# A change to a kernel

A Trainium2 kernel in raw Bass. Each change is traced through the code before it is run; then its result is given, and at the end why.

## The inputs

The reference program's inputs, by name, type and shape:

~~~text
x: float32 [8, 100, 2048]
ctx_4096: float32 [8, 722, 2048]
g_xattn: float32 [1]
g_ffn: float32 [1]
L0_ffn_qweight: int32 [2048, 1536]
L0_ffn_weight_scale: float32 [2048, 1]
L0_ffn_weight_zero_point: float32 [2048, 1]
L0_ffn_bias: float32 [2048]
~~~

## The kernel

This version passes the check below. Parts that the changes do not touch are left out, as marked.

~~~python
from contextlib import ExitStack
import concourse.bass as bass
from concourse import mybir
F32 = mybir.dt.float32
F32R = mybir.dt.float32r
F16 = mybir.dt.float16
I32 = mybir.dt.int32
U16 = mybir.dt.uint16
ALU = mybir.AluOpType
ACT = mybir.ActivationFunctionType
AX = mybir.AxisListType
EPS = 1e-5
X_SCALE = 256.0
BIAS16 = 1024 + 32
def flamingo_block(nc, x, ctx_in, g_xattn, g_ffn, qweight, wscale, wzero, wbias, out):
    B, R, D = x.shape
    K = ctx_in.shape[1]
    N, WP = qweight.shape
    P = 128
    CH = D // P
    GW = K // 2
    assert K % 2 == 0 and GW <= 512 and R <= P
    ROWS = [P, P, GW - 2 * P] * 2
    FIRST = [0, P, 2 * P, GW, GW + P, GW + 2 * P]
    NT = len(ROWS)
    NCH = D // 512
    G4 = D // 4
    LAST = B - 1
    RING = 5
    HALVED = 5
    PAIRS = 3
    ORDER = [0, 1, 2, 5, 3, 4]
    LAST_ORDER = [0, 1, 5, 3, 2, 4]
    AHEAD = 3
    MW = GW + GW % 2
    NB = N // 512
    MT = -(-B * R // P)
    MROWS = [min(P, B * R - m * P) for m in range(MT)]
    RT = 4
    EARLY = (LAST * R) // P
    TAIL = MROWS[-1]
    STRIPS = P // 32
    assert TAIL <= 32 and CH % STRIPS == 0 and EARLY == MT - 2
    with ExitStack() as stack:
        def sb(name, shape, dt=F32):
            return stack.enter_context(nc.sbuf_tensor(name, shape, dt))
        def psum(name, shape):
            return stack.enter_context(nc.psum_tensor(name, shape, F32))
        def sem(name):
            return stack.enter_context(nc.semaphore(name))
        x1_dram = nc.dram_tensor("x1_scratch", (B, R, D), F32, kind="Internal").ap()
        rows_dram = nc.dram_tensor("rows_scratch", (B * R, D), F32, kind="Internal").ap()
        rs_dram = nc.dram_tensor("rs_scratch", (B * R, 1), F32, kind="Internal").ap()
        x1_rows = x1_dram.rearrange("b r d -> (b r) d")
        out_rows = out.rearrange("b r n -> (b r) n")
        raw = sb("raw", [P, 2, NT, D])
        xT_tail = sb("xT_tail", [P, 2, CH, 32], F16)
        with ExitStack() as attention:
            qT = attention.enter_context(nc.sbuf_tensor("qT", [P, 2, CH, R], F32R))
            khi, klo = (attention.enter_context(nc.sbuf_tensor(name, [P, RING, MW], F32R)) for name in ("khi", "klo"))
        consts = sb("consts", [P, 3, D])
        sb("consts_rest", [P, 736])
        assert 3 * D + 736 >= 2 * CH * R + 2 * RING * MW + 32
        xa = sb("xa", [P, D])
        xres = [sb(f"xres{k}", [P, D]) for k in range(2)]
        E = sb("E", [P, 2, GW])
        ph = sb("ph", [P, 2, HALVED, R], F32R)
        pT = sb("pT", [P, R])
        ident = sb("ident", [P, P])
        ident16 = sb("ident16", [P, P], F16)
        fold = sb("fold", [P, 32])
        fold_r = sb("fold_r", [P, 32], F32R)
        stats = sb("stats", [P, 2, NCH, 6])
        mr = sb("mr", [P, 2, 2])
        ln = sb("ln", [P, 2, 4])
        half = sb("half", [P, 1])
        soft = sb("soft", [P, 2, 4])
        shift = sb("shift", [P, 2])
        rsum = sb("rsum", [P, 2])
        rneg = sb("rneg", [P, 2])
        rs_all = sb("rs_all", [P, MT])
        gates = sb("gates", [P, 2])
        scale = sb("scale", [P, 2])
        tg = sb("tg", [P, 3])
        with ExitStack() as attention:
            vhi, vlo = (attention.enter_context(nc.sbuf_tensor(name, [P, PAIRS, D], F32R)) for name in ("vhi", "vlo"))
        with ExitStack() as ahead:
            parts_hi, parts_lo = (ahead.enter_context(nc.sbuf_tensor(name, [P, 512], F32R)) for name in ("parts_hi", "parts_lo"))
        late = sb("late", [P, 2 * PAIRS, D])
        def region(par, t, n=1):
            return raw[:, par, t:t + n, :].rearrange("p t d -> p (t d)")
        wraw = [region(0, 2 * k)[:, 0:WP].bitcast(I32) for k in range(2)]
        unp = [region(0, 1)[:, k * 1024:(k + 1) * 1024].bitcast(U16).rearrange("p (j g) -> p j g", j=4) for k in range(2)]
        WT = [region(0, 4, 2).bitcast(F16).rearrange("p (c n) -> p c n", c=CH),
              region(1, 3, 2).bitcast(F16).rearrange("p (c n) -> p c n", c=CH)]
        wn = [xa[:, k * 1024:(k + 1) * 1024].bitcast(F16) for k in range(2)]
        scB, bB, cB = (consts[:, k, :] for k in range(3))
        xrow = [xa[:, :], region(1, 2), late[:, 2, :]]
        XROW = [(0, 0), (0, 1), (1, 0), (0, 2), (2, 0), (1, 1), (0, 3)]
        xT = [b.bitcast(F16).rearrange("p (h c r) -> p h c r", h=2, c=CH)
              for b in (region(0, 3), region(1, 0), region(1, 1), late[:, 4, :], region(1, 5), xres[LAST % 2][:, :])] + [xT_tail]
        x1t = [late[:, 3, k * 512:(k + 1) * 512] for k in range(4)]
        ot = [late[:, 5, k * 512:(k + 1) * 512] for k in range(4)]
        S = psum("S", [P, 2, 512])
        S0 = psum("S0", [P, 2, 512])
        pv = [psum(f"pv{n}", [P, 512]) for n in range(2)] + [S0[:, n, :] for n in range(2)]
        T = [psum(f"T{k}", [P, 512]) for k in range(2)] + pv[0:2]
        ACC = [S[:, 0, :], S[:, 1, :]] + [b[:, :] for b in pv[0:2]] + pv[2:]
        NA = len(ACC)
        s_raw = [[sem(f"s_raw{p}{t}") for t in range(NT)] for p in range(2)]
        s_first = [[[sem(f"s_first{b}{g}{c}") for c in range(NCH)] for g in range(2)] for b in range(2)]
        s_xa0 = [sem(f"s_xa0{c}") for c in range(NCH)]
        s_xa = sem("s_xa")
        s_xres = [sem(f"s_xres{k}") for k in range(2)]
        s_gate = sem("s_gate")
        s_x1out = [sem(f"s_x1out{k}") for k in range(2)]
        s_rsout = sem("s_rsout")
        s_rsin = [sem(f"s_rsin{k}") for k in range(2)]
        s_w = [sem(f"s_w{k}") for k in range(2)]
        s_rowsout = sem("s_rowsout")
        s_xrow = [sem(f"s_xrow{k}") for k in range(3)]
        s_scB, s_bB, s_cB = sem("s_scB"), sem("s_bB"), sem("s_cB")
        s_x1t = [sem(f"s_x1t{k}") for k in range(4)]
        s_out = [sem(f"s_out{k}") for k in range(4)]
        s_id0 = sem("s_id0")
        s_id = sem("s_id")
        s_half = sem("s_half")
# ... lines 128 to 148 left out
        s_q = sem("s_q")
        s_shift = sem("s_shift")
        s_phi = sem("s_phi")
        s_vhi = sem("s_vhi")
        s_vlo = sem("s_vlo")
        s_vused = sem("s_vused")
        s_rows = sem("s_rows")
        s_rs = sem("s_rs")
# ... lines 157 to 175 left out
        FILL = {}
        fills = [0] * len(T)
        def fill(kind, i, n, first=0):
            for f in range(first, first + n):
                k = f % 4 if kind == "S" or kind == "q" and i < 2 else f % 2
                FILL[kind, i, f] = k, fills[k]
                fills[k] += 1
# ... lines 183 to 207 left out
        fill("W", RT + 3, 2)
        def bank(kind, i, f):
            return FILL[kind, i, f]
        def w_tiles_after(nb, m):
            if m == 4 and nb + 2 < NB:
                return [(nb + 2) * RT]
            if m < RT - 1 and 1 <= nb < NB - 1:
                return [(nb + 1) * RT + m + 1]
            return []
        def tile(j):
            nb, p = divmod(j, MT)
            return nb, p if nb < NB - 1 or p < MT - 2 else 2 * MT - 3 - p
        def batches_for(m):
            return -(-min(B * R, (m + 1) * P) // R)
        def halved(b):
            return HALVED if b < LAST else PAIRS
        def lo_made(eng, b, t):
            eng.wait_ge(s_vlo, b * HALVED + t + 1)
        def x1_stored(eng, n):
            for k in range(2):
                eng.wait_ge(s_x1out[k], 16 * len(range(k, n, 2)))
        block = stack.enter_context(nc.Block())
        @block.sync
        def _(sp):
            def load_ctx(b, t):
                sp.dma_start(raw[0:ROWS[t], b % 2, t, :], ctx_in[b, FIRST[t]:FIRST[t] + ROWS[t], :]).then_inc(s_raw[b % 2][t], 16)
            def used(b, t):
                if t < halved(b):
                    lo_made(sp, b, t)
                    if b == 0:
                        sp.wait_ge(s_scores, 1)
                else:
                    sp.wait_ge(s_pvt, b + 1)
            def next_x(b):
                k, u = bank("q", b - 1, 3)
                sp.wait_ge(s_turned[k], u + 1)
                sp.dma_start(xa[0:R, :], x[b]).then_inc(s_xa, 16)
            def next_xres(i):
                if i >= 2:
                    sp.wait_ge(s_rowsout, 16 * (i - 1))
                sp.dma_start(xres[i % 2][0:R, :], x[i]).then_inc(s_xres[i % 2], 16)
            def x1_out(i):
                sp.wait_ge(s_x1, i * NCH + NCH)
                sp.dma_start(x1_dram[i], xres[i % 2][0:R, :]).then_inc(s_x1out[i % 2], 16)
            def rows_out(i):
                sp.wait_ge(s_rows, i + 1)
                src = xres[i % 2 if i < LAST else 1 - i % 2]
                sp.dma_start(rows_dram[i * R:(i + 1) * R, :], src[0:R, :]).then_inc(s_rowsout, 16)
            def piece(c):
                return slice(c * 512, (c + 1) * 512)
            for c in (0, 2):
                sp.dma_start(xa[0:R, piece(c)], x[0, :, piece(c)]).then_inc(s_xa0[c], 16)
            def context_pieces(b):
                for g in range(2):
                    for c in range(NCH):
                        for t in range(3 * g, 3 * g + 3):
                            sp.dma_start(raw[0:ROWS[t], b, t, piece(c)],
                                         ctx_in[b, FIRST[t]:FIRST[t] + ROWS[t], piece(c)]).then_inc(s_first[b][g][c], 16)
            context_pieces(0)
            next_x(1)
# ... lines 268 to 286 left out
            def load_w(n):
                if n >= 2:
                    sp.wait_ge(s_u, n - 1)
                sp.dma_start(wraw[n % 2], qweight[n * P:(n + 1) * P, :]).then_inc(s_w[n % 2], 16)
            def load_rows(m):
                if m == 0:
                    k, u = bank("q", LAST, 3)
                    sp.wait_ge(s_turned[k], u + 1)
                elif m == 4:
                    sp.wait_ge(s_pv, B * NCH)
                elif XROW[m][1]:
                    k, u = bank("x", XROW.index((XROW[m][0], XROW[m][1] - 1)), 3)
                    sp.wait_ge(s_turned[k], u + 1)
                sp.wait_ge(s_rowsout, 16 * batches_for(m))
                k, u = XROW[m]
                sp.dma_start(xrow[k][0:MROWS[m], :], rows_dram[m * P:m * P + MROWS[m], :]).then_inc(s_xrow[k], 16)
            def load_x1(j):
                nb, m = tile(j)
                r = MROWS[m]
                if j == 0:
                    x1_stored(sp, LAST)
                if nb == 0 and m == EARLY:
                    x1_stored(sp, B)
                if j >= 4:
                    sp.wait_ge(s_o, j - 3)
                sp.dma_start(x1t[j % 4][0:r, :], x1_rows[m * P:m * P + r, nb * 512:(nb + 1) * 512]).then_inc(s_x1t[j % 4], 16)
# ... lines 313 to 332 left out
            load_w(RT)
            rows_out(LAST - 1)
            load_rows(3)
            load_w(RT + 1)
            load_rows(4)
            load_w(RT + 2)
            x1_out(LAST)
            for j in range(2):
                load_x1(j)
            sp.wait_ge(s_rsout, 16 * LAST)
            sp.dma_start(rs_all[:, 0:EARLY], rs_dram[0:EARLY * P, :].rearrange("(m p) o -> p (m o)", p=P),
                         allow_slow_non_contiguous=True).then_inc(s_rsin[0], 16)
            rows_out(LAST)
            for j in range(2, 4):
                load_x1(j)
            load_w(RT + 3)
            load_rows(5)
            load_rows(6)
            sp.wait_ge(s_rsout, 16 * B)
            for k in range(EARLY, MT):
                sp.dma_start(rs_all[0:MROWS[k], k:k + 1], rs_dram[k * P:k * P + MROWS[k], :],
                             allow_slow_non_contiguous=True).then_inc(s_rsin[1], 16)
            for j in range(NB * MT - 1):
                    nb, m = tile(j)
                    r = MROWS[m]
                    sp.wait_ge(s_o, j + 1)
                    sp.dma_start(out_rows[m * P:m * P + r, nb * 512:(nb + 1) * 512], ot[j % 4][0:r, :]).then_inc(s_out[j % 4], 16)
                    if j + 4 < NB * MT:
                        load_x1(j + 4)
                    if nb == 0 and m in (1, 3):
                        load_w(2 * RT + m // 2)
                    for n in w_tiles_after(nb, m):
# ... lines 365 to 368 left out
            for h in range(2):
                sp.wait_ge(s_o, j + 1 + h)
                sp.dma_start(out_rows[m * P:m * P + MROWS[m], nb * 512 + 256 * h:nb * 512 + 256 * h + 256],
                             ot[j % 4][0:MROWS[m], 256 * h:256 * h + 256]).then_inc(s_last, 16)
            for k in range(4):
                sp.wait_ge(s_out[k], 16 * len(range(k, NB * MT - 1, 4)))
            sp.wait_ge(s_last, 32)
        @block.gpsimd
        def _(pool):
# ... lines 378 to 391 left out
            def rstd(k, b):
                q = done[0]
                done[0] += 1
                vt, y0, a, c = (ln[0:R, k, i:i + 1] for i in range(4))
                to = X_SCALE if k else 1.0
                dst = mr[0:R, k, 1:2] if k or b >= 2 else scale[0:R, b:b + 1]
                pool.wait_ge(s_aggr[k], b + 1)
                pool.tensor_scalar(vt, mr[0:R, k, 1:2], EPS, None, ALU.add).then_inc(s_var, 1)
                pool.wait_ge(s_var, q + 1)
                pool.tensor_tensor(y0, vt, half[0:R, :], ALU.pow).then_inc(s_pow, 1)
                pool.wait_ge(s_pow, q + 1)
                pool.tensor_tensor(a, y0, y0, ALU.mult).then_inc(s_nt, 1)
                pool.wait_ge(s_nt, q * 4 + 1)
                pool.tensor_tensor(a, a, vt, ALU.mult).then_inc(s_nt, 1)
                pool.wait_ge(s_nt, q * 4 + 2)
                pool.tensor_scalar(c, a, -0.5 * to, 1.5 * to, ALU.mult, ALU.add).then_inc(s_nt, 1)
                pool.wait_ge(s_nt, q * 4 + 3)
                pool.tensor_tensor(dst, y0, c, ALU.mult).then_inc(s_nt, 1)
                pool.wait_ge(s_nt, q * 4 + 4)
                pool.tensor_tensor(a, mr[0:R, k, 0:1], dst, ALU.mult).then_inc(s_shift, 1)
                pool.wait_ge(s_shift, q + 1)
                pool.tensor_scalar(shift[0:R, k:k + 1], a, -1.0, None, ALU.mult).then_inc(s_rstd[k], 1)
            def context_lo(b, t):
                r = ROWS[t]
                pool.wait_ge(s_vhi, b * HALVED + t + 1)
                k = (b * HALVED + t) % PAIRS
                pool.tensor_tensor(vlo[0:r, k, :], raw[0:r, b % 2, t, :], vhi[0:r, k, :].bitcast(F32),
                                   ALU.subtract).then_inc(s_vlo, 1)
            def rs_out(i):
                pool.wait_ge(s_rows, i + 1)
                if i >= 2:
                    pool.wait_ge(s_rsout, 16 * (i - 1))
                pool.tensor_scalar(rneg[0:R, i % 2:i % 2 + 1], rsum[0:R, i % 2:i % 2 + 1], -1.0, None, ALU.mult).then_inc(s_rs, 1)
                pool.wait_ge(s_rs, i + 1)
                if i >= 1:
                    pool.wait_ge(s_rsout, 16 * i)
                pool.dma_start(rs_dram[i * R:(i + 1) * R, :], rneg[0:R, i % 2:i % 2 + 1]).then_inc(s_rsout, 16)
            rstd(0, 0)
            rstd(0, 1)
            pool.wait_ge(s_q, NCH + 1)
            for t in range(PAIRS):
                context_lo(0, t)
            for i in range(B):
                if i + 2 < B:
                    rstd(0, i + 2)
                if i == LAST - 1:
                    rstd(1, i - 1)
                for t in range(PAIRS, halved(i)):
                    context_lo(i, t)
                if i >= 1 and i != LAST - 1:
                    rstd(1, i - 1)
                if i < LAST:
                    for t in range(PAIRS):
                        context_lo(i + 1, t)
                if i >= 1:
                    rs_out(i - 1)
            rstd(1, LAST)
            rs_out(LAST)
        @block.scalar
        def _(act):
            def copied(kind, i, f, dst, src, **how):
                k, u = bank(kind, i, f)
                act.wait_ge(s_turned[k], u + 1)
                act.activation(dst, src(T[k]), ACT.Copy, **how).then_inc(s_free[k], 1)
            def queries(b, fills=range(4)):
                for f in fills:
                    k, u = bank("q", b, f)
                    act.wait_ge(s_turned[k], u + 1)
                    act.activation(qT[:, 0, 4 * f:4 * f + 4, :], T[k][:, 0:4 * R].rearrange("p (c r) -> p c r", r=R),
                                   ACT.Copy).then_inc(s_qhi, 1)
            def keys_hi(b, between):
                for f in range(2 * CH):
                    if f in between:
                        between[f]()
                    k, u = bank("S", b, f)
                    act.wait_ge(s_turned[k], u + 1)
                    act.activation(khi[:, (b * 2 * CH + f) % RING, 0:GW], T[k][:, 0:GW], ACT.Copy).then_inc(s_khi, 1)
            def context_hi(b, t):
                n = b * HALVED + t
                if n >= PAIRS:
                    was, tile = divmod(n - PAIRS, HALVED)
                    if tile == ORDER[-1]:
                        act.wait_ge(s_pv, was * NCH + NCH)
                    else:
                        act.wait_ge(s_vused, was * (HALVED - 1) + tile + 1)
                act.activation(vhi[0:ROWS[t], n % PAIRS, :], raw[0:ROWS[t], b % 2, t, :], ACT.Copy).then_inc(s_vhi, 1)
            def ln1_norm(b):
                act.wait_ge(s_rstd[0], b + 1)
                act.activation(xa[0:R, :], xa[0:R, :], ACT.Identity, bias=shift[0:R, 0:1], scale=mr[0:R, 0, 1:2]).then_inc(s_q, 1)
            def ln2_norm(b):
                act.wait_ge(s_rstd[1], b + 1)
                if b < LAST:
                    act.wait_ge(s_x1out[b % 2], 16 * (b // 2) + 16)
                else:
                    act.wait_ge(s_rowsout, 16 * LAST)
                if b >= 2:
                    act.wait_ge(s_rs, b - 1)
                dst = xres[b % 2 if b < LAST else 1 - b % 2]
                act.activation(dst[0:R, :], xres[b % 2][0:R, :], ACT.Identity, bias=shift[0:R, 1:2], scale=mr[0:R, 1, 1:2],
                               accum_out=rsum[0:R, b % 2:b % 2 + 1]).then_inc(s_rows, 1)
            def exps(b):
                if b >= 1:
                    k, u = bank("P", b - 1, 1)
                    act.wait_ge(s_turned[k], u + 1)
                act.wait_ge(s_nmax, b + 1)
                act.activation(E[0:R, :, :], (S if b else S0)[0:R, :, 0:GW], ACT.Exp, bias=soft[0:R, b % 2, 0:1],
                               scale=scale[0:R, b:b + 1] if b < 2 else 1.0, accum_out=soft[0:R, b % 2, 1:2]).then_inc(s_exp, 1)
            def probs(b):
                k, u = bank("P", b, 0)
                act.wait_ge(s_turned[k], u + 1)
                act.activation(ph[:, 0, 0:2, :], T[k][:, 0:2 * R].rearrange("p (t r) -> p t r", r=R), ACT.Copy)
                act.activation(ph[0:ROWS[2], 0, 2, :], T[k][0:ROWS[2], 2 * R:3 * R], ACT.Copy).then_inc(s_phi, 1)
                k, u = bank("P", b, 1)
                act.wait_ge(s_turned[k], u + 1)
                if b >= 1:
                    act.wait_ge(s_pv, b * NCH)
                src = T[k][:, 0:2 * R].rearrange("p (t r) -> p t r", r=R)
                if b < LAST:
                    act.activation(pT[0:ROWS[5], :], T[k][0:ROWS[5], 2 * R:3 * R], ACT.Copy)
                    act.activation(ph[:, 0, 3:5, :], src, ACT.Copy).then_inc(s_phi, 1)
                else:
                    act.activation(E[:, :, 0:R], src, ACT.Copy).then_inc(s_phi, 1)
            def rows_hi(m, half):
                if m == 5:
                    x1_stored(act, B)
                r = MROWS[m]
                for f in (2 * half, 2 * half + 1):
                    k, u = bank("x", m, f)
                    act.wait_ge(s_turned[k], u + 1)
                    act.activation(xT[m][:, 0, 4 * f:4 * f + 4, :], T[k][:, :].rearrange("p (c r) -> p c r", r=r),
                                   ACT.Copy).then_inc(s_hi, 1)
            def tail_hi():
                k, u = bank("x", MT - 1, 0)
                act.wait_ge(s_turned[k], u + 1)
                act.activation(xT[MT - 1][:, 0, :, :], T[k][:, :].rearrange("p (c r) -> p c r", r=TAIL), ACT.Copy).then_inc(s_hi, 1)
            def weights(n):
                nb, rt = divmod(n, RT)
                for f in range(2):
                    copied("W", n, f, WT[nb % 2][:, 8 * f:8 * f + 8, rt * P:(rt + 1) * P],
                           lambda t: t[:, :].bitcast(F16).rearrange("p (c n) -> p c n", n=P), bias=-float(BIAS16))
            def weights_exact(n):
                if n >= 2 * RT + 2:
                    act.wait_ge(s_wt[(n - 2) % RT], 16 * ((n - 2) // RT - 1))
                act.wait_ge(s_u, n + 1)
                act.activation(wn[n % 2], unp[n % 2].rearrange("p j g -> p (j g)").bitcast(F16), ACT.Copy,
                               bias=-float(BIAS16)).then_inc(s_wn, 1)
            def weights_turned(n):
                nb, rt = divmod(n, RT)
                act.wait_ge(s_y, (nb - 1) * MT)
                act.wait_ge(s_wn, n - 2 * RT + 1)
                act.dma_start_transpose(WT[nb % 2][:, :, rt * P:(rt + 1) * P], wn[n % 2]).then_inc(s_wt[rt], 16)
            def strips(nb):
                if nb == 0:
                    act.wait_ge(s_fold, 1 + STRIPS)
                    act.activation(fold_r[:, :], fold[:, :], ACT.Copy).then_inc(s_fold_r, 1)
                else:
                    act.wait_ge(s_y, nb * MT)
                act.wait_ge(s_strips, nb + 1)
                j = nb * MT + MT - 1 - (nb == NB - 1)
                act.activation(parts_hi[:, :], ACC[j % NA][:, :], ACT.Copy).then_inc(s_parts_hi, 1)
            for c in (1, 3):
                act.dma_start(xa[0:R, c * 512:(c + 1) * 512], x[0, :, c * 512:(c + 1) * 512]).then_inc(s_xa0[c], 16)
            queries(0)
            keys_hi(0, {17: lambda: context_hi(0, 0), 22: lambda: context_hi(0, 1), 27: lambda: context_hi(0, 2)})
            queries(1)
            act.dma_start(xa[0:R, :], x[2]).then_inc(s_xa, 16)
            def first_exps():
                exps(0)
                act.wait_ge(s_gate, 32)
                act.activation(tg[:, 0:2], gates[:, :], ACT.Tanh).then_inc(s_tanh, 1)
            for i in range(LAST):
                between = {}
                if i == 0:
                    between[7] = first_exps
                if i >= 1:
# ... lines 567 to 621 left out
        def _(dve):
            def stats_piece(k, b, src, c):
                dve.bn_stats(stats[0:R, k, c, :], src[0:R, c * 512:(c + 1) * 512]).then_inc(s_stat[k], 1)
            def mean_and_variance(k, b):
                dve.wait_ge(s_stat[k], b * NCH + NCH)
                if k == 0 and b in (1, 2):
                    dve.wait_ge(s_rstd[0], b)
                if b >= 1:
                    dve.wait_ge(s_rows if k else s_q, b if k else NCH + b - 1)
                dve.bn_aggr(mr[0:R, k, :], stats[0:R, k, :, :].rearrange("p a b -> p (a b)")).then_inc(s_aggr[k], 1)
            def ln1_stats(b, c):
                if b == 0:
                    dve.wait_ge(s_xa0[c], 16)
                elif c == 0:
                    dve.wait_ge(s_xa, 16 * b)
                stats_piece(0, b, xa, c)
                if c == NCH - 1:
                    mean_and_variance(0, b)
            def centred(b):
                dve.wait_ge(s_aggr[0], b + 1)
                for p in [xa[0:R, c * 512:(c + 1) * 512] for c in range(NCH)] if b == 0 else [xa[0:R, :]]:
                    dve.tensor_scalar(p, p, mr[0:R, 0, 0:1], None, ALU.subtract).then_inc(s_q, 1)
            def row_max(b):
                dve.wait_ge(s_scores, b + 1)
                nmax = soft[0:R, b % 2, 0:1]
                scores = S if b else S0
                if b >= 2:
                    dve.tensor_reduce(nmax, scores[0:R, :, 0:GW], AX.XY, ALU.max, negate=True).then_inc(s_nmax, 1)
                else:
                    dve.tensor_reduce(nmax, scores[0:R, :, 0:GW], AX.XY, ALU.max, negate=True).then_inc(s_max, 1)
                    dve.wait_ge(s_max, b + 1)
                    dve.wait_ge(s_rstd[0], b + 1)
                    dve.tensor_scalar(nmax, nmax, scale[0:R, b:b + 1], None, ALU.mult).then_inc(s_nmax, 1)
            def coef(b):
                dve.wait_ge(s_exp, b + 1)
                dve.reciprocal(soft[0:R, b % 2, 2:3], soft[0:R, b % 2, 1:2]).then_inc(s_rcp, 1)
                if b == 0:
                    dve.wait_ge(s_tanh, 1)
                dve.wait_ge(s_rcp, b + 1)
                dve.tensor_scalar(soft[0:R, b % 2, 3:4], soft[0:R, b % 2, 2:3], tg[0:R, 0:1], None, ALU.mult).then_inc(s_coef, 1)
            def residual(i):
                dve.wait_ge(s_xres[i % 2], 16 * (i // 2) + 16)
                dve.wait_ge(s_coef, i + 1)
                for n in range(NCH):
                    dve.wait_ge(s_pv, i * NCH + n + 1)
                    piece = xres[i % 2][0:R, n * 512:(n + 1) * 512]
                    dve.scalar_tensor_tensor(out=piece, in0=pv[n][0:R, :], scalar=soft[0:R, i % 2, 3:4], in1=piece,
                                             op0=ALU.mult, op1=ALU.add).then_inc(s_x1, 1)
            def ln2_stats(i):
                dve.wait_ge(s_x1, i * NCH + NCH)
                for c in range(NCH):
                    stats_piece(1, i, xres[i % 2], c)
                mean_and_variance(1, i)
            def probs_lo(b):
# ... lines 676 to 683 left out
                if b == LAST:
                    dve.tensor_copy(pT[0:ROWS[5], :], T[k][0:ROWS[5], 2 * R:3 * R]).then_inc(s_free[k], 1)
                    return
                dve.tensor_tensor(ph[:, 1, 3:5, :], T[k][:, 0:2 * R].rearrange("p (t r) -> p t r", r=R),
                                  ph[:, 0, 3:5, :].bitcast(F32), ALU.subtract).then_inc(s_free[k], 1)
            def rows_lo(m, half):
                r = MROWS[m]
                for f in (2 * half, 2 * half + 1):
                    k, u = bank("x", m, f)
                    dve.wait_ge(s_hi, 4 * m + f + 1)
                    hi, lo = (xT[m][:, h, 4 * f:4 * f + 4, :] for h in range(2))
                    dve.tensor_tensor(lo, T[k][:, :].rearrange("p (c r) -> p c r", r=r), hi, ALU.subtract).then_inc(s_free[k], 1)
            def tail_lo():
                k, u = bank("x", MT - 1, 0)
                dve.wait_ge(s_hi, 4 * (MT - 1) + 1)
                hi, lo = (xT[MT - 1][:, h, :, :] for h in range(2))
                dve.tensor_tensor(lo, T[k][:, :].rearrange("p (c r) -> p c r", r=TAIL), hi, ALU.subtract).then_inc(s_free[k], 1)
            def unpack_piece(n, k):
# ... lines 702 to 716 left out
                else:
                    dve.wait_ge(s_u1, n + 1)
                    dve.tensor_scalar(unp[n % 2][:, 1, :], unp[n % 2][:, 1, :], 0x6400, None,
                                      ALU.bitwise_or).then_inc(s_u, 1)
            def unpack(n):
                for k in range(5):
                    unpack_piece(n, k)
            def scale_and_bias():
                dve.wait_ge(s_scB, 16)
                dve.tensor_scalar(scB, scB, tg[:, 2:3], None, ALU.mult).then_inc(s_k, 1)
                dve.wait_ge(s_bB, 16)
                dve.tensor_scalar(bB, bB, tg[:, 1:2], None, ALU.mult).then_inc(s_consts, 1)
            def shares():
                dve.wait_ge(s_cB, 16)
                dve.wait_ge(s_k, 1)
                dve.scalar_tensor_tensor(out=cB, in0=cB, scalar=32.0, in1=scB, op0=ALU.subtract, op1=ALU.mult).then_inc(s_consts, 1)
            def before(j):
                nb, m = tile(j)
                r, cols, t = MROWS[m], slice(nb * 512, (nb + 1) * 512), x1t[j % 4]
                if j == 0:
                    dve.wait_ge(s_consts, 2)
                    dve.wait_ge(s_rsin[0], 16)
                if nb == 0 and m == EARLY:
                    dve.wait_ge(s_rsin[1], 16 * (MT - EARLY))
                dve.wait_ge(s_x1t[j % 4], 16 * (j // 4) + 16)
                dve.scalar_tensor_tensor(out=t[0:r, :], in0=cB[0:r, cols], scalar=rs_all[0:r, m:m + 1], in1=t[0:r, :],
                                         op0=ALU.mult, op1=ALU.add).then_inc(s_e1, 1)
                dve.wait_ge(s_e1, j + 1)
                dve.tensor_tensor(t[0:r, :], t[0:r, :], bB[0:r, cols], ALU.add).then_inc(s_e2, 1)
            def after(j):
                nb, m = tile(j)
                r, o = MROWS[m], ot[j % 4]
                if j >= 4:
                    dve.wait_ge(s_out[j % 4], 16 * (j // 4))
                halves = 2 if j == NB * MT - 1 else 1
                w = 512 // halves
                for h in range(halves):
                    part, cols = slice(h * w, (h + 1) * w), slice(nb * 512 + h * w, nb * 512 + (h + 1) * w)
                    dve.wait_ge(s_y, j + 1 + h)
                    dve.tensor_tensor(o[0:r, part], ACC[(j + h) % NA][0:r, part], scB[0:r, cols], ALU.mult).then_inc(s_mul, 1)
                    dve.wait_ge(s_mul, j + 1 + h)
                    dve.wait_ge(s_e2, j + 1)
                    dve.tensor_tensor(o[0:r, part], o[0:r, part], x1t[j % 4][0:r, part], ALU.add).then_inc(s_o, 1)
            def strips_lo(nb):
                j = nb * MT + MT - 1 - (nb == NB - 1)
                dve.wait_ge(s_parts_hi, nb + 1)
                dve.tensor_tensor(parts_lo[:, :], ACC[j % NA][:, :], parts_hi[:, :].bitcast(F32), ALU.subtract).then_inc(s_parts, 1)
            def queries_lo(b, fills=range(4)):
                for f in fills:
                    k, u = bank("q", b, f)
                    dve.wait_ge(s_qhi, 4 * b + f + 1)
                    dve.tensor_tensor(qT[:, 1, 4 * f:4 * f + 4, :], T[k][:, 0:4 * R].rearrange("p (c r) -> p c r", r=R),
                                      qT[:, 0, 4 * f:4 * f + 4, :].bitcast(F32), ALU.subtract).then_inc(s_free[k], 1)
            def keys_lo(b, between):
                for f in range(2 * CH):
                    if f in between:
                        between[f]()
                    k, u = bank("S", b, f)
                    slot = (b * 2 * CH + f) % RING
                    dve.wait_ge(s_khi, b * 2 * CH + f + 1)
                    dve.tensor_tensor(klo[:, slot, 0:GW], T[k][:, 0:GW], khi[:, slot, 0:GW].bitcast(F32),
                                      ALU.subtract).then_inc(s_free[k], 1)
            dve.memset(khi[:, :, GW:MW].bitcast(F32), 0.0).then_inc(s_pad, 1)
            dve.memset(klo[:, :, GW:MW].bitcast(F32), 0.0).then_inc(s_pad, 1)
            def pieces_of(b, first, step):
                return {first + step * c: lambda c=c: ln1_stats(b, c) for c in range(NCH)}
            def first_coef():
                coef(0)
                dve.tensor_scalar(tg[:, 2:3], tg[:, 1:2], 1.0 / X_SCALE, None, ALU.mult).then_inc(s_tg, 1)
                dve.wait_ge(s_tg, 1)
            for c in range(NCH):
# ... lines 788 to 863 left out
        def _(pe):
            def turn(kind, i, f, blocks):
                k, u = bank(kind, i, f)
                if u >= 1:
                    pe.wait_ge(s_free[k], u)
                for dst, src, n in blocks:
                    last = pe.transpose(dst(T[k]), src, ident[0:n, 0:n])
                last.then_inc(s_turned[k], 1)
            def written(kind, i, f):
                k, u = bank(kind, i, f)
                pe.wait_ge(s_free[k], u + 1)
            def at(j, width, r=P):
                return lambda t: t[0:r, j * width:(j + 1) * width]
            def queries(b, fills=range(4)):
                for f in fills:
                    if b == 0:
                        pe.wait_ge(s_q, f + 1)
                    elif f == 0:
                        pe.wait_ge(s_q, b + NCH)
                    turn("q", b, f, [(at(j, R), xa[0:R, (4 * f + j) * P:(4 * f + j + 1) * P], R) for j in range(4)])
            def scores(b, between={}):
                into = S if b else S0
                for f in range(2 * CH + AHEAD):
                    if f in between:
                        between[f]()
                    if f < 2 * CH:
# ... lines 890 to 892 left out
                        elif b >= 2 and c == 0:
                            for t in range(3):
                                pe.wait_ge(s_raw[b % 2][3 * g + t], 16 * (b // 2))
                        if b >= 2 and f in (2, 3):
                            pe.wait_ge(s_x1, (b - 2) * NCH + f - 1)
                        turn("S", b, f, [(lambda s, t=t: s[:, t * P:t * P + ROWS[t]],
                                          raw[0:ROWS[t], b % 2, 3 * g + t, c * P:(c + 1) * P], ROWS[t]) for t in range(3)])
# ... lines 900 to 914 left out
            def probs(b):
                pe.wait_ge(s_exp, b + 1)
                for f in range(2):
                    turn("P", b, f, [(at(t, R, ROWS[t]), E[0:R, f, t * P:t * P + ROWS[t]], R) for t in range(3)])
            def attend(b, between={}):
                seen = set()
                for o, t in enumerate(ORDER if b < LAST else LAST_ORDER):
# ... lines 922 to 930 left out
                    if t < halved(b):
# ... lines 932 to 939 left out
                        for a, n in steps:
# ... lines 941 to 943 left out
                            if first and a == 0 and b >= 1:
                                pe.wait_ge(s_x1, (b - 1) * NCH + n + 1)
                            last = pe.matmul(pv[n][0:R, :], ph[0:r, p, t, :], v[0:r, k, n * 512:(n + 1) * 512],
                                             start=(first and a == 0), stop=(final and a == 2))
# ... lines 948 to 962 left out
            def normed(m, fills):
                r = MROWS[m]
                if 0 in fills:
                    pe.wait_ge(s_xrow[XROW[m][0]], 16 * XROW[m][1] + 16)
                for f in fills:
                    n = 512 // r
                    turn("x", m, f, [(at(j, r), xrow[XROW[m][0]][0:r, 4 * gb * P + q:4 * (gb + 1) * P:4], r)
                                     for j in range(n) for q, gb in [divmod(n * f + j, G4 // P)]])
            def weights(n):
                if n == 0:
                    pe.wait_ge(s_id, 2)
                pe.wait_ge(s_u, n + 1)
                for f in range(2):
                    k, u = bank("W", n, f)
                    pe.wait_ge(s_free[k], u)
                    for c in range(8 * f, 8 * f + 8):
                        q, gb = divmod(c, G4 // P)
                        last = pe.transpose(T[k][:, :].bitcast(F16)[:, (c % 8) * P:(c % 8 + 1) * P],
                                            unp[n % 2][:, q, gb * P:(gb + 1) * P].bitcast(F16), ident16[:, :])
                    last.then_inc(s_turned[k], 1)
            def multiply(nb, m, between={}):
# ... lines 984 to 997 left out
                elif j < NA:
                    pe.wait_ge(s_x1, LAST * NCH + j - 1)
                else:
                    pe.wait_ge(s_mul, j - NA + 1)
# ... lines 1002 to 1014 left out
            def multiply_tail(nb):
                j = nb * MT + MT - 1 - (nb == NB - 1)
                if nb == 0:
                    written("x", MT - 1, 0)
                pe.wait_ge(s_mul, j - NA + 1)
                for c in range(0, CH, STRIPS):
                    for h in range(2):
                        for k in range(STRIPS):
                            last = pe.matmul(ACC[j % NA][32 * k:32 * k + TAIL, :], xT[MT - 1][:, h, c + k, :],
                                             WT[nb % 2][:, c + k, :], start=(c == 0 and h == 0),
                                             stop=(c == CH - STRIPS and h == 1), tile_position=(0, 32 * k))
                last.then_inc(s_strips, 1)
            def add_strips(nb):
                j = nb * MT + MT - 1 - (nb == NB - 1)
                pe.wait_ge(s_parts, nb + 1)
                if nb == 0:
                    pe.wait_ge(s_fold_r, 1)
                pe.matmul(ACC[j % NA][0:TAIL, :], fold_r[:, 0:TAIL], parts_hi[:, :], start=True, stop=False)
                pe.matmul(ACC[j % NA][0:TAIL, :], fold_r[:, 0:TAIL], parts_lo[:, :], start=False, stop=True).then_inc(s_y, 1)
            pe.wait_ge(s_id, 1)
            for _ in range(30):
# ... lines 1036 to 1066 left out
_INS = ["x", "ctx_4096", "g_xattn", "g_ffn", "L0_ffn_qweight", "L0_ffn_weight_scale", "L0_ffn_weight_zero_point", "L0_ffn_bias"]
def kernel(**inputs):
# ... lines 1069 to 1073 left out
    for name in _INS:
        a = np.ascontiguousarray(inputs[name])
        arrays[f"in_{name}"] = a
        args.append(nc.dram_tensor(f"in_{name}", a.shape, mybir.dt.from_np(a.dtype), kind="ExternalInput").ap())
    shape = np.asarray(inputs["x"]).shape
    args.append(nc.dram_tensor("out_y", shape, F32, kind="ExternalOutput").ap())
# ... lines 1080 to 1083 left out
~~~

## The check

Each version is built for the chip and then run in the instruction-level simulator with its race detector on. The run must end, and the outputs must be finite and agree with the reference within bounds. A version can fail by a data race, a semaphore race, a deadlock, NaN or inf, wrong values, a read of memory that it has not written, or a refusal by the build. The simulator fills memory that was never written with NaN and refuses most reads of bytes that still belong to an earlier tile. The race detector takes semaphore waits and drains, with what follows from them, as order. Queue order serves between TensorE's matmuls and transposes, except in the row-tile case below; on another engine it does not order a compute instruction's write after an earlier compute instruction's read, whatever the distance. It also counts as data races, when nothing orders them, two engines on one PSUM bank and 32-partition quadrant, reads included; two matmuls from different row tiles of one tiling mode into one bank and quadrant; and two Pool instructions in which different Q7 cores both read or both write the same 16 partitions, the cores being counted from each operand's start partition. A wait on an engine's compute instruction covers its earlier compute instructions. Most reads of SBUF or PSUM bytes last written under another tensor's name are refused, padding included.

## Change 1, to the kernel above

~~~diff
--- before.py
+++ after.py
@@ -49,11 +49,10 @@
         def sem(name):
             return stack.enter_context(nc.semaphore(name))
         x1_dram = nc.dram_tensor("x1_scratch", (B, R, D), F32, kind="Internal").ap()
-        rows_dram = nc.dram_tensor("rows_scratch", (B * R, D), F32, kind="Internal").ap()
-        rs_dram = nc.dram_tensor("rs_scratch", (B * R, 1), F32, kind="Internal").ap()
+        rows_dram = nc.dram_tensor("rows_scratch", (B * R, D + 1), F32, kind="Internal").ap()
         x1_rows = x1_dram.rearrange("b r d -> (b r) d")
         out_rows = out.rearrange("b r n -> (b r) n")
-        raw = sb("raw", [P, 2, NT, D])
+        raw = sb("raw", [P, 2, NT, D + 8])
         xT_tail = sb("xT_tail", [P, 2, CH, 32], F16)
         with ExitStack() as attention:
             qT = attention.enter_context(nc.sbuf_tensor("qT", [P, 2, CH, R], F32R))
@@ -61,8 +60,8 @@
         consts = sb("consts", [P, 3, D])
         sb("consts_rest", [P, 736])
         assert 3 * D + 736 >= 2 * CH * R + 2 * RING * MW + 32
-        xa = sb("xa", [P, D])
-        xres = [sb(f"xres{k}", [P, D]) for k in range(2)]
+        xa = sb("xa", [P, D + 8])
+        xres = [sb(f"xres{k}", [P, D + 8]) for k in range(2)]
         E = sb("E", [P, 2, GW])
         ph = sb("ph", [P, 2, HALVED, R], F32R)
         pT = sb("pT", [P, R])
@@ -76,8 +75,6 @@
         half = sb("half", [P, 1])
         soft = sb("soft", [P, 2, 4])
         shift = sb("shift", [P, 2])
-        rsum = sb("rsum", [P, 2])
-        rneg = sb("rneg", [P, 2])
         rs_all = sb("rs_all", [P, MT])
         gates = sb("gates", [P, 2])
         scale = sb("scale", [P, 2])
@@ -87,18 +84,19 @@
         with ExitStack() as ahead:
             parts_hi, parts_lo = (ahead.enter_context(nc.sbuf_tensor(name, [P, 512], F32R)) for name in ("parts_hi", "parts_lo"))
         late = sb("late", [P, 2 * PAIRS, D])
-        def region(par, t, n=1):
-            return raw[:, par, t:t + n, :].rearrange("p t d -> p (t d)")
+        def region(par, t, n=1, more=0):
+            return raw[:, par, t:t + n, :].rearrange("p t d -> p (t d)")[:, 0:n * D + more]
         wraw = [region(0, 2 * k)[:, 0:WP].bitcast(I32) for k in range(2)]
         unp = [region(0, 1)[:, k * 1024:(k + 1) * 1024].bitcast(U16).rearrange("p (j g) -> p j g", j=4) for k in range(2)]
         WT = [region(0, 4, 2).bitcast(F16).rearrange("p (c n) -> p c n", c=CH),
               region(1, 3, 2).bitcast(F16).rearrange("p (c n) -> p c n", c=CH)]
         wn = [xa[:, k * 1024:(k + 1) * 1024].bitcast(F16) for k in range(2)]
         scB, bB, cB = (consts[:, k, :] for k in range(3))
-        xrow = [xa[:, :], region(1, 2), late[:, 2, :]]
+        xrow = [xa[:, 0:D + 1], region(1, 2, 1, 1),
+                late[:, 1:3, :].rearrange("p t d -> p (t d)")[:, D - 8:2 * D - 7]]
         XROW = [(0, 0), (0, 1), (1, 0), (0, 2), (2, 0), (1, 1), (0, 3)]
         xT = [b.bitcast(F16).rearrange("p (h c r) -> p h c r", h=2, c=CH)
-              for b in (region(0, 3), region(1, 0), region(1, 1), late[:, 4, :], region(1, 5), xres[LAST % 2][:, :])] + [xT_tail]
+              for b in (region(0, 3), region(1, 0), region(1, 1), late[:, 4, :], region(1, 5), xres[LAST % 2][:, 0:D])] + [xT_tail]
         x1t = [late[:, 3, k * 512:(k + 1) * 512] for k in range(4)]
         ot = [late[:, 5, k * 512:(k + 1) * 512] for k in range(4)]
         S = psum("S", [P, 2, 512])
@@ -114,8 +112,6 @@
         s_xres = [sem(f"s_xres{k}") for k in range(2)]
         s_gate = sem("s_gate")
         s_x1out = [sem(f"s_x1out{k}") for k in range(2)]
-        s_rsout = sem("s_rsout")
-        s_rsin = [sem(f"s_rsin{k}") for k in range(2)]
         s_w = [sem(f"s_w{k}") for k in range(2)]
         s_rowsout = sem("s_rowsout")
         s_xrow = [sem(f"s_xrow{k}") for k in range(3)]
@@ -230,7 +226,7 @@
         @block.sync
         def _(sp):
             def load_ctx(b, t):
-                sp.dma_start(raw[0:ROWS[t], b % 2, t, :], ctx_in[b, FIRST[t]:FIRST[t] + ROWS[t], :]).then_inc(s_raw[b % 2][t], 16)
+                sp.dma_start(raw[0:ROWS[t], b % 2, t, 0:D], ctx_in[b, FIRST[t]:FIRST[t] + ROWS[t], :]).then_inc(s_raw[b % 2][t], 16)
             def used(b, t):
                 if t < halved(b):
                     lo_made(sp, b, t)
@@ -241,18 +237,18 @@
             def next_x(b):
                 k, u = bank("q", b - 1, 3)
                 sp.wait_ge(s_turned[k], u + 1)
-                sp.dma_start(xa[0:R, :], x[b]).then_inc(s_xa, 16)
+                sp.dma_start(xa[0:R, 0:D], x[b]).then_inc(s_xa, 16)
             def next_xres(i):
                 if i >= 2:
                     sp.wait_ge(s_rowsout, 16 * (i - 1))
-                sp.dma_start(xres[i % 2][0:R, :], x[i]).then_inc(s_xres[i % 2], 16)
+                sp.dma_start(xres[i % 2][0:R, 0:D], x[i]).then_inc(s_xres[i % 2], 16)
             def x1_out(i):
                 sp.wait_ge(s_x1, i * NCH + NCH)
-                sp.dma_start(x1_dram[i], xres[i % 2][0:R, :]).then_inc(s_x1out[i % 2], 16)
+                sp.dma_start(x1_dram[i], xres[i % 2][0:R, 0:D]).then_inc(s_x1out[i % 2], 16)
             def rows_out(i):
                 sp.wait_ge(s_rows, i + 1)
                 src = xres[i % 2 if i < LAST else 1 - i % 2]
-                sp.dma_start(rows_dram[i * R:(i + 1) * R, :], src[0:R, :]).then_inc(s_rowsout, 16)
+                sp.dma_start(rows_dram[i * R:(i + 1) * R, :], src[0:R, 0:D + 1]).then_inc(s_rowsout, 16)
             def piece(c):
                 return slice(c * 512, (c + 1) * 512)
             for c in (0, 2):
@@ -297,6 +293,8 @@
                 elif XROW[m][1]:
                     k, u = bank("x", XROW.index((XROW[m][0], XROW[m][1] - 1)), 3)
                     sp.wait_ge(s_turned[k], u + 1)
+                if XROW[m][1]:
+                    sp.wait_ge(s_rs, XROW.index((XROW[m][0], XROW[m][1] - 1)) + 1)
                 sp.wait_ge(s_rowsout, 16 * batches_for(m))
                 k, u = XROW[m]
                 sp.dma_start(xrow[k][0:MROWS[m], :], rows_dram[m * P:m * P + MROWS[m], :]).then_inc(s_xrow[k], 16)
@@ -339,19 +337,12 @@
             x1_out(LAST)
             for j in range(2):
                 load_x1(j)
-            sp.wait_ge(s_rsout, 16 * LAST)
-            sp.dma_start(rs_all[:, 0:EARLY], rs_dram[0:EARLY * P, :].rearrange("(m p) o -> p (m o)", p=P),
-                         allow_slow_non_contiguous=True).then_inc(s_rsin[0], 16)
             rows_out(LAST)
             for j in range(2, 4):
                 load_x1(j)
             load_w(RT + 3)
             load_rows(5)
             load_rows(6)
-            sp.wait_ge(s_rsout, 16 * B)
-            for k in range(EARLY, MT):
-                sp.dma_start(rs_all[0:MROWS[k], k:k + 1], rs_dram[k * P:k * P + MROWS[k], :],
-                             allow_slow_non_contiguous=True).then_inc(s_rsin[1], 16)
             for j in range(NB * MT - 1):
                     nb, m = tile(j)
                     r = MROWS[m]
@@ -415,17 +406,12 @@
                 r = ROWS[t]
                 pool.wait_ge(s_vhi, b * HALVED + t + 1)
                 k = (b * HALVED + t) % PAIRS
-                pool.tensor_tensor(vlo[0:r, k, :], raw[0:r, b % 2, t, :], vhi[0:r, k, :].bitcast(F32),
+                pool.tensor_tensor(vlo[0:r, k, :], raw[0:r, b % 2, t, 0:D], vhi[0:r, k, :].bitcast(F32),
                                    ALU.subtract).then_inc(s_vlo, 1)
-            def rs_out(i):
-                pool.wait_ge(s_rows, i + 1)
-                if i >= 2:
-                    pool.wait_ge(s_rsout, 16 * (i - 1))
-                pool.tensor_scalar(rneg[0:R, i % 2:i % 2 + 1], rsum[0:R, i % 2:i % 2 + 1], -1.0, None, ALU.mult).then_inc(s_rs, 1)
-                pool.wait_ge(s_rs, i + 1)
-                if i >= 1:
-                    pool.wait_ge(s_rsout, 16 * i)
-                pool.dma_start(rs_dram[i * R:(i + 1) * R, :], rneg[0:R, i % 2:i % 2 + 1]).then_inc(s_rsout, 16)
+            def row_sums(m):
+                k, u = XROW[m]
+                pool.wait_ge(s_xrow[k], 16 * u + 16)
+                pool.tensor_scalar(rs_all[0:MROWS[m], m:m + 1], xrow[k][0:MROWS[m], D:D + 1], -1.0, None, ALU.mult).then_inc(s_rs, 1)
             rstd(0, 0)
             rstd(0, 1)
             pool.wait_ge(s_q, NCH + 1)
@@ -440,13 +426,16 @@
                     context_lo(i, t)
                 if i >= 1 and i != LAST - 1:
                     rstd(1, i - 1)
+                if i == LAST - 1:
+                    row_sums(0)
                 if i < LAST:
                     for t in range(PAIRS):
                         context_lo(i + 1, t)
-                if i >= 1:
-                    rs_out(i - 1)
+            for m in (1, 2):
+                row_sums(m)
             rstd(1, LAST)
-            rs_out(LAST)
+            for m in range(3, MT):
+                row_sums(m)
         @block.scalar
         def _(act):
             def copied(kind, i, f, dst, src, **how):
@@ -474,21 +463,19 @@
                         act.wait_ge(s_pv, was * NCH + NCH)
                     else:
                         act.wait_ge(s_vused, was * (HALVED - 1) + tile + 1)
-                act.activation(vhi[0:ROWS[t], n % PAIRS, :], raw[0:ROWS[t], b % 2, t, :], ACT.Copy).then_inc(s_vhi, 1)
+                act.activation(vhi[0:ROWS[t], n % PAIRS, :], raw[0:ROWS[t], b % 2, t, 0:D], ACT.Copy).then_inc(s_vhi, 1)
             def ln1_norm(b):
                 act.wait_ge(s_rstd[0], b + 1)
-                act.activation(xa[0:R, :], xa[0:R, :], ACT.Identity, bias=shift[0:R, 0:1], scale=mr[0:R, 0, 1:2]).then_inc(s_q, 1)
+                act.activation(xa[0:R, 0:D], xa[0:R, 0:D], ACT.Identity, bias=shift[0:R, 0:1], scale=mr[0:R, 0, 1:2]).then_inc(s_q, 1)
             def ln2_norm(b):
                 act.wait_ge(s_rstd[1], b + 1)
                 if b < LAST:
                     act.wait_ge(s_x1out[b % 2], 16 * (b // 2) + 16)
                 else:
                     act.wait_ge(s_rowsout, 16 * LAST)
-                if b >= 2:
-                    act.wait_ge(s_rs, b - 1)
                 dst = xres[b % 2 if b < LAST else 1 - b % 2]
-                act.activation(dst[0:R, :], xres[b % 2][0:R, :], ACT.Identity, bias=shift[0:R, 1:2], scale=mr[0:R, 1, 1:2],
-                               accum_out=rsum[0:R, b % 2:b % 2 + 1]).then_inc(s_rows, 1)
+                act.activation(dst[0:R, 0:D], xres[b % 2][0:R, 0:D], ACT.Identity, bias=shift[0:R, 1:2], scale=mr[0:R, 1, 1:2],
+                               accum_out=dst[0:R, D:D + 1]).then_inc(s_rows, 1)
             def exps(b):
                 if b >= 1:
                     k, u = bank("P", b - 1, 1)
@@ -554,7 +541,7 @@
             queries(0)
             keys_hi(0, {17: lambda: context_hi(0, 0), 22: lambda: context_hi(0, 1), 27: lambda: context_hi(0, 2)})
             queries(1)
-            act.dma_start(xa[0:R, :], x[2]).then_inc(s_xa, 16)
+            act.dma_start(xa[0:R, 0:D], x[2]).then_inc(s_xa, 16)
             def first_exps():
                 exps(0)
                 act.wait_ge(s_gate, 32)
@@ -639,7 +626,7 @@
                     mean_and_variance(0, b)
             def centred(b):
                 dve.wait_ge(s_aggr[0], b + 1)
-                for p in [xa[0:R, c * 512:(c + 1) * 512] for c in range(NCH)] if b == 0 else [xa[0:R, :]]:
+                for p in [xa[0:R, c * 512:(c + 1) * 512] for c in range(NCH)] if b == 0 else [xa[0:R, 0:D]]:
                     dve.tensor_scalar(p, p, mr[0:R, 0, 0:1], None, ALU.subtract).then_inc(s_q, 1)
             def row_max(b):
                 dve.wait_ge(s_scores, b + 1)
@@ -735,9 +722,8 @@
                 r, cols, t = MROWS[m], slice(nb * 512, (nb + 1) * 512), x1t[j % 4]
                 if j == 0:
                     dve.wait_ge(s_consts, 2)
-                    dve.wait_ge(s_rsin[0], 16)
-                if nb == 0 and m == EARLY:
-                    dve.wait_ge(s_rsin[1], 16 * (MT - EARLY))
+                if nb == 0:
+                    dve.wait_ge(s_rs, m + 1)
                 dve.wait_ge(s_x1t[j % 4], 16 * (j // 4) + 16)
                 dve.scalar_tensor_tensor(out=t[0:r, :], in0=cB[0:r, cols], scalar=rs_all[0:r, m:m + 1], in1=t[0:r, :],
                                          op0=ALU.mult, op1=ALU.add).then_inc(s_e1, 1)
~~~

### Trace

1. Hunks in order.
- `rows_dram` gains a column (D + 1) and `rs_dram` goes. `raw`, `xa` and `xres` rows become D + 8 wide. `rsum` and `rneg` go.
- `region` cuts to n*D + more. `xrow` views become D + 1 wide, and `xrow[2]` now starts in late row 1. `xT[5]` is cut to 0:D.
- `s_rsout` and `s_rsin` go. Loads, stores, `ln1_norm`, `centred`, `context_hi` and `context_lo` are cut to 0:D. `rows_out` sends D + 1 columns.
- `load_rows` waits on `s_rs` before a buffer's reuse. SP loses the `rs_all` loads.
- Pool's `rs_out` becomes `row_sums(m)`, placed differently. `ln2_norm` loses its `s_rs` wait and accumulates into `dst[0:R, D:D + 1]`.
- `before` waits `s_rs >= m + 1` when nb == 0.

2. Sizes. Four q fills of four chunks give CH = 16, D = 2048, NCH = 4. `XROW` has 7 entries, so MT = 7. The tail's `rearrange` of 512 columns into 16 chunks gives TAIL = 32, so B*R = 800. B = 8, R = 100 satisfies `EARLY == MT - 2` (700 // 128 = 5) and serves as the worked shape.

3. Space, bytes per partition: raw 2*6*2056*4 = 98688; xT_tail 2048; consts 24576 plus 2944; xa 8224; xres 16448; E at most 2912 (the consts assertion bounds MW by 364); ph 4000; pT 400; the identities and folds 1024; small tensors about 340; late 49152. The sum is about 210756. The Trainium skill's SBUF page leaves about 208 KiB = 212992. Growth is only 384 + 32 + 64 - 16 = 464. It fits, with over 2000 bytes for alignment padding.

4. Do the views of `raw` still sit inside their own slots? `region(0, 4, 2)` covers flat 0:4096 of 4112: slot 4 and 2040 words of slot 5. `region(1, 3, 2)` stays in slots 3 and 4 and does not meet `region(1, 5)`. `region(1, 2, 1, 1)` takes 2049 of 2056 words, inside slot 2. Single regions end at D. No new overlap arises.

5. `xrow[2]` is late[:, 1:3] flat 2040:4089, that is late row 1 words 2040..2047 and late row 2 words 0..2040. Late rows 0..2 lie over `vhi` slots 0..2, so the last 8 words of `vhi` slot 1 are a new overlap. Can the load meet a live reader? `elif m == 4: sp.wait_ge(s_pv, B * NCH)` waits for all attention products; those consumed every `vlo`, whose producer read `vhi`. `parts_hi` and `parts_lo` occupy only words 0..1023 of late row 0. That wait closes it; x1t (row 3), xT[3] (row 4) and ot (row 5) are untouched.

6. Who writes column D of `rows_dram`? `ln2_norm` writes 0:D as its output and D as `accum_out`, both for rows 0:R, both F32. `rows_out` waits `s_rows >= i + 1` and sends 0:D + 1. All 2049 columns are written under xres's name before the read. `load_rows(m)` waits 16*batches_for(m): m = 0 gives 2 batches, m = 2 gives 4, m = 4 gives 7, m = 5 and 6 give 8. The DMA shapes agree at 2049.

7. Is the accumulator cell overwritten while an earlier `rows_out` reads it, now that the `s_rs` wait is gone? For b = 2, `next_xres(2)` waits `s_rowsout >= 16`, then x loads, then residual, `s_x1`, `x1_out`, and `ln2_norm` waits `s_x1out`. For b = 6 the same chain starts at 80. For b = 7, dst is xres[0] and the wait is 16*LAST = 112, covering `rows_out(6)`. Every reuse has an order, and the removed wait protected only `rsum`.

8. Did `rs_out`'s `s_rows` wait protect Pool's next `rstd(1, i)` write of `shift` column 1? `rstd` waits `s_aggr[1] >= i + 1`, and `mean_and_variance(1, i)` waits `s_rows >= i` before the aggregate. The old reader of `shift` is therefore finished. `vlo` rewrites still follow `s_vhi`, which follows `s_vused` or `s_pv`.

9. `row_sums`: Pool waits `s_xrow[k] >= 16*u + 16`, reads one F32 SBUF column and writes a column of `rs_all`, legal for Pool and free of PSUM. Order m = 0..6, so `s_rs = m + 1` means tile m. Reuse: m = 1 waits 1; m = 3 waits XROW.index((0,1)) + 1 = 2; m = 5 waits index (1,0) + 1 = 3; m = 6 waits index (0,2) + 1 = 4. Each prior reader is finished. After m = 6, `wn` overwrites xa words 0:2048 only; column 2048 is not among them. All operands start at partition 0, so each core keeps its own partitions.

10. Can the new waits close a cycle? At i = 6, Pool runs `rstd(1, 5)` and `context_lo(6, 3..4)`, then `row_sums(0)`, ahead of `context_lo(7, ...)`. `load_rows(0)` needs two row stores and the last turn of q batch 7. That turn needs `rstd(0, 7)`, run at i = 5. `mean_and_variance(1, 6)` needs `s_rows >= 6`, hence `rstd(1, 5)`, already past. `rows_out(LAST - 1)`, which needs `rstd(1, 6)` at i = 7, is printed just before `load_rows(3)`. The place of `load_rows(0)` itself is in lines left out; a wait there on `context_lo(7, ...)` ahead of it cannot be excluded, nor is one shown.

11. Later Pool trips. At i = 7 it runs `rstd(1, 6)`, then sums 1 and 2. `load_rows(3)` needs sum 1, which does not need `rstd(1, 7)`. `load_rows(2)` needs batch 7's tile 2 finished, and its `context_lo` precedes on Pool. `rows_out(LAST)` needs `rstd(1, 7)`, which follows sums 1 and 2 only. Sums 5 and 6 follow `load_rows(5)` and `load_rows(6)`, placed after `rows_out(LAST)`. No cycle appears among these.

12. DVE: old `before(0)` waited for a DMA issued after `load_rows(4)` and `rs_out(6)`; new waits for tiles 0 and 1 need less. `before(2)` onward already needed x1 loads issued after `rows_out(LAST)`, hence after `rstd(1, 7)`. `before(5)` and `before(6)` formerly waited for DMAs issued after `load_rows(6)`, so the new need adds only Pool sums. For nb > 0, DVE has already passed `s_rs >= 7`, so `rs_all` stays ordered.

13. Values: the sum over 2048 normalised columns, negated, is unchanged and lands at row p of tile m, matching the former rearranged `rs_dram` load. The transposes slice only up to word 2047, so the sum never enters the product.

14. Weighing. No unordered access, unwritten byte or space fault was found. The riskiest new access is the `xrow[2]` load over `vhi` slot 1's end, closed by `sp.wait_ge(s_pv, B * NCH)`. The residual risk is a cycle around `row_sums(0)` in unprinted queue order. The forecast is that the version passes.

Verdict before the run: it passes the check (chance of passing: 85 in 100).

### Result

The version passed the check. It also gave the right result on a Trainium2 chip.

## Why change 1 passed

A near version failed with a data race:

~~~text
RaceCondition: Single-core race (core 0)
READ(xa) without proper synchronization with prior op WRITE(xa) that updates s_xrow0 to 32, but this READ only waited on s_xrow0 >= 16. The prior op is SDMA packets on HWDGE queue of SP (qSPDynamicHW) engines 0,1,2,3,4,5,6,7,8,9,10,11,12,13,14,15 (#120 on engine 0).
Prior Instruction I-244 :  SP DMACopy wait:S[s_rowsout]>=48 out=[dt.float32@xa_set:[[2056, 128], [1, 2049]]] in=[dt.float32@rows_scratch_set+262272:[[2049, 128], [1, 2049]]] queue=qSPDynamicHW mode=Copy oob_is_err=True cce_op=AluOpType.bypass single_packet=False ant_dge_precooked=True  update:S[s_xrow0]+=16
[cut]
~~~

From that version to this one:

~~~diff
--- before.py
+++ after.py
@@ -294,5 +294,5 @@
                     k, u = bank("x", XROW.index((XROW[m][0], XROW[m][1] - 1)), 3)
                     sp.wait_ge(s_turned[k], u + 1)
-                if XROW[m][1] and m > 1:
+                if XROW[m][1]:
                     sp.wait_ge(s_rs, XROW.index((XROW[m][0], XROW[m][1] - 1)) + 1)
                 sp.wait_ge(s_rowsout, 16 * batches_for(m))
@@ -427,12 +427,13 @@
                 if i >= 1 and i != LAST - 1:
                     rstd(1, i - 1)
+                if i == LAST - 1:
+                    row_sums(0)
                 if i < LAST:
                     for t in range(PAIRS):
                         context_lo(i + 1, t)
-                if i == LAST:
-                    for m in range(EARLY - 2):
-                        row_sums(m)
+            for m in (1, 2):
+                row_sums(m)
             rstd(1, LAST)
-            for m in range(EARLY - 2, MT):
+            for m in range(3, MT):
                 row_sums(m)
         @block.scalar
~~~

The delicate place is the second load into `xrow[0]`. `xrow[0]` now has two readers: PE, which turns columns 0:D, and Pool's `row_sums(m)`, which reads column D. The turn wait in `load_rows` covers only PE. Pool is covered by `if XROW[m][1]: sp.wait_ge(s_rs, XROW.index(...) + 1)`. For m = 1 the pair is (0, 1), the earlier one (0, 0) has index 0, and SP waits `s_rs >= 1`, the increment of `row_sums(0)`.

In the near version `and m > 1` skipped this wait for m = 1. Its message names the SP load with source offset 262272 = 128 * 2049, which is row 128, so `load_rows(1)`. That load raises `s_xrow0` to 32, while the read waited only for 16. The read's instruction is cut. It is likely `row_sums(0)`, because PE's turns of tile 0 are already waited for. The load's wait `s_rowsout >= 48` is 3 batches and fits R = 100.

The rule comes from the message and the check: a load that overwrites a buffer must be ordered after every engine's read of it. In the kernel before the change no Pool instruction read `xrow`; the sums went through `rsum`, `rneg` and `rs_dram`, so the turn wait sufficed there. The near version on a chip: not run.

The trace in hindsight. The forecast was right. Step 9 decided it: it recounts waits 1, 2, 3 and 4 for m = 1, 3, 5 and 6, and "m = 1 waits 1" is the wait the near version lacks. Step 14 ranks the `xrow[2]` load as riskiest instead; step 5 closes that one correctly.

Step 11 is false in "follows sums 1 and 2 only": `row_sums(0)` also precedes `rstd(1, LAST)` on Pool, so sums 0, 1 and 2. Nothing changes, since it runs earlier still. The same step's "needs batch 7's tile 2 finished" rests on left-out lines; printed `load_rows(2)` waits only on `s_rowsout`.

Step 10 left open where `load_rows(0)` stands in SP's order; the pass settles that no deadlock arises. Step 3's 210756 and 464 recount correctly.

To carry over. When a column added to a reused buffer gives it a reader on another engine, check for each reload, the first reuse included, that the loading queue waits for that reader as well as for the old one.
